# A change to a kernel

A Trainium2 kernel in raw Bass. Each change is traced through the code before it is run; then its result is given, and at the end why.

## The inputs

From the reference program:

~~~python
kernel_name = 'mk_adaln_ffn_d2_seqx_r4_fc2c5a'
~~~

The reference program's inputs, by name, type and shape:

~~~text
x: float32 [128, 64, 256]
cond_1024: float32 [128, 256]
L0_cond_W: float32 [256, 512]
L0_cond_b: float32 [256]
L0_cond_alpha: float32 [256]
L0_ffn_clip_x: float32 [1]
L0_ffn_clip_down: float32 [1]
L0_ffn_w_gate: float32 [704, 256]
L0_ffn_w_up: float32 [704, 256]
L0_ffn_w_down: float32 [256, 704]
L1_cond_w_q: float32 [256, 256]
L1_cond_b_q: float32 [256]
L1_cond_w_k: float32 [256, 256]
L1_cond_b_k: float32 [256]
L1_cond_w_v: float32 [256, 256]
L1_cond_b_v: float32 [256]
L1_cond_w_o: float32 [256, 256]
L1_cond_b_o: float32 [256]
L1_cond_w_f1: float32 [256, 1024]
L1_cond_b_f1: float32 [1024]
L1_cond_w_f2: float32 [1024, 256]
L1_cond_b_f2: float32 [256]
L1_cond_w_ada: float32 [256, 1536]
L1_cond_b_ada: float32 [1536]
L1_ffn_weight: float32 [256, 256]
L1_ffn_bias: float32 [256]
~~~

## The kernel

This version passes the check below. Parts that the changes do not touch are left out, as marked.

~~~python
import math
from contextlib import ExitStack
import numpy as np
import concourse.bass as bass
from concourse import mybir
F32 = mybir.dt.float32
BF16 = mybir.dt.bfloat16
I32 = mybir.dt.int32
ALU = mybir.AluOpType
ACT = mybir.ActivationFunctionType
AX = mybir.AxisListType
P = 128
# ... lines 13 to 23 left out
GT = GR // P
# ... lines 25 to 49 left out
    def wait(self, back=0):
# ... lines 51 to 324 left out
def recurrence(nc, dr, k):
# ... lines 326 to 329 left out
    with ctx:
# ... lines 331 to 439 left out
        def _(dve):
            def turn_x(u, i):
                dve.wait_ge(x_turned, i * U + (u + 1))
                nc.vector.tensor_copy(xt[:, u % 4, :, :], xps[u % 2][:, 0:C * P].rearrange("p (c b) -> p c b", c=C)).then_inc(xt_ready, 1)
            def turn(i, first, last):
                for u in range(U):
# ... lines 446 to 451 left out
                    if not (last and u + 2 >= U):
                        turn_x(u + 2, i)
# ... lines 454 to 465 left out
            turn_x(0, 0)
            turn_x(1, 0)
# ... lines 468 to 480 left out
    S = T // (NP // C)
# ... lines 482 to 812 left out
def norm_scales(nc, k, prefix):
    N = ROWS // P
    ctx = ExitStack()
    with ctx:
# ... lines 817 to 819 left out
        norm_sq_ready, w_ready, var_ready = m.sem("norm_sq_ready"), m.sem("w_ready"), m.sem("var_ready")
# ... lines 821 to 823 left out
        def _(act):
# ... lines 825 to 830 left out
            act.wait_ge(w_ready, 1)
# ... lines 832 to 836 left out
        def _(dve):
# ... lines 838 to 849 left out
            nc.vector.tensor_scalar(t["w"], t["d"], 1.0, None, ALU.add).then_inc(w_ready, 1)
            dve.wait_ge(w_ready, 1)
# ... lines 852 to 914 left out
def attention(nc, dr, k):
    ctx = ExitStack()
    with ctx:
# ... lines 918 to 957 left out
        S = {n: t[:, :] for n, t in sc.items()}
# ... lines 959 to 980 left out
        def from_turn(i, n):
            return not isinstance(i, int) or i >= n
        @block.sync
        def _(sp):
            def load(g):
                sp.dma_start(xf[:, :, :], row_group(k["x_dram"], g)).then_inc(s["xf_loaded"], 16)
            def turn(i):
                head, front, mid, tail = stages(i)
# ... lines 989 to 994 left out
                if mid:
# ... lines 996 to 998 left out
                if front:
# ... lines 1000 to 1009 left out
        def _(pool):
# ... lines 1011 to 1018 left out
            def norm(n):
# ... lines 1020 to 1024 left out
                if from_turn(n, 1):
# ... lines 1026 to 1028 left out
            def modulate(g):
                for c in range(C):
                    pool.wait_ge(s["utm_ready"], g * C + (c + 1))
                    pool.tensor_tensor(ut[:, c, :].rearrange("p (b t) -> p b t", t=T), utm[:, c, :].rearrange("p (b t) -> p b t", t=T),
                                       adg[:, 0, c, :].unsqueeze(2).broadcast_to([P, GB, T]), ALU.add).then_inc(s["ut_ready"], 1)
# ... lines 1034 to 1039 left out
            def turn(i):
                head, front, mid, tail = stages(i)
                if head:
# ... lines 1043 to 1056 left out
                if head:
                    modulate(i + 1)
                if front:
# ... lines 1060 to 1064 left out
                if head:
                    clip_u(i + 1)
                if mid:
# ... lines 1068 to 1073 left out
            modulate(0)
# ... lines 1075 to 1077 left out
        def _(pe):
            def turn_x(g):
                pe.wait_ge(s["xhat_ready"], (g + 1) * GT)
                if from_turn(g, 1):
                    pe.wait_ge(s["y_ready"], g * GT - 1)
                for c in range(C):
                    for j in range(GT):
                        last = nc.tensor.transpose(fA[:, c * GR + j * P:c * GR + (j + 1) * P], xhat[:, j, c * P:(c + 1) * P], k["ident"][:, :])
                last.then_inc(s["xt_ready"], 1)
            def turn_u(g):
                pe.wait_ge(s["ut_ready"], (g + 1) * C)
                if from_turn(g, 1):
# ... lines 1090 to 1094 left out
            def turn(i):
                head, front, mid, tail = stages(i)
# ... lines 1097 to 1132 left out
                if front:
                    products(0)
                for e in range(GB + 1):
                    if mid and e < GB:
                        scores(e)
                    if mid and e >= 1:
                        values(e - 1)
                    if front and e < GT - 1:
                        products(e + 1)
                    if head and e == 5:
                        turn_x(i + 1)
                if mid:
# ... lines 1145 to 1149 left out
                if head:
                    turn_u(i + 1)
                if mid:
                    pe.wait_ge(s["ot_ready"], i * C)
                if front:
# ... lines 1155 to 1157 left out
                if mid:
# ... lines 1159 to 1163 left out
                if front:
                    for b in range(C, 2 * C):
                        if mid:
                            pe.wait_ge(s["yo_ready"], i * GT - 2 * (2 * C - 1 - b))
                        turn_qk(b)
            turn_x(0)
# ... lines 1170 to 1172 left out
        def _(act):
            nc.scalar.preload_act_table_set("natural_log_exp_and_others")
            act.wait_ge(s["const_ready"], 1)
            def norms_u(g):
                act.wait_ge(s["ur_ready"], g + 1)
                for j in range(GT):
                    if from_turn(g, 1) or j:
                        act.wait_ge(s["un_ready"], g * GT + j)
                    nc.scalar.activation(junk[:, :], fB[:, j * D:(j + 1) * D], ACT.Square, accum_out=sc["un2"][:, j:j + 1]).then_inc(s["un_ready"], 1)
            def turn(i):
                head, front, mid, tail = stages(i)
                def square_y(j):
                    act.wait_ge(s["y_ready"], i * GT + (j + 1))
                    if from_turn(i, 1) or j >= 2:
# ... lines 1187 to 1193 left out
                for e in range(GB):
                    if mid:
                        exponentials(e)
                    if front and e < GT:
                        square_y(e)
                    if tail and e == 0:
                        for j in range(GT):
                            act.wait_ge(s["a_ready"], (i - 2) * GT + (j + 1))
                            if from_turn(i, 3) or j:
# ... lines 1203 to 1207 left out
                    if front and e == 5:
# ... lines 1209 to 1212 left out
                if mid:
# ... lines 1214 to 1216 left out
                if head:
                    norms_u(i + 1)
                if mid:
                    for j in range(GT):
                        act.wait_ge(s["yo_ready"], (i - 1) * GT + (j + 1))
                        if from_turn(i, 2) or j:
                            act.wait_ge(s["yn_ready"], (i - 1) * GT + j)
                        nc.scalar.activation(junk2[:, :], yo[:, j, :], ACT.Square, accum_out=sc["yn2"][:, j:j + 1]).then_inc(s["yn_ready"], 1)
                if front:
# ... lines 1226 to 1233 left out
        def _(dve):
# ... lines 1235 to 1237 left out
            def gather(g):
                if from_turn(g, 1):
                    dve.wait_ge(s["ut_ready"], g * C)
                nc.vector.tensor_copy(adg[:, :, :, :], k["adat"][:, 0:2, :, bass.ds(g * GB, GB)]).then_inc(s["adg_ready"], 1)
            def modulate(g):
                dve.wait_ge(s["adg_ready"], g + 1)
                dve.wait_ge(s["xt_ready"], g + 1)
                for c in range(C):
                    nc.vector.tensor_tensor(utm[:, c, :].rearrange("p (b t) -> p b t", t=T), fA[:, c * GR:(c + 1) * GR].rearrange("p (b t) -> p b t", t=T),
                                            adg[:, 1, c, :].unsqueeze(2).broadcast_to([P, GB, T]), ALU.mult).then_inc(s["utm_ready"], 1)
            def turn(i):
                head, front, mid, tail = stages(i)
                def gated():
# ... lines 1251 to 1256 left out
                    for j in range(GT):
                        dve.wait_ge(s["a_ready"], (i - 2) * GT + (j + 1))
                        if from_turn(i, 3) or j:
# ... lines 1260 to 1262 left out
                def product(j):
                    dst = (fA, fB)[j % 2]
                    if j == 0:
                        dve.wait_ge(s["su_ready"], i + 1)
                        if mid:
# ... lines 1268 to 1282 left out
                def moved():
                    dve.wait_ge(s["mob_ready"], i - 1)
                    if from_turn(i, 3):
# ... lines 1286 to 1291 left out
                def moments():
                    for j in range(GT):
                        dve.wait_ge(s["x1_ready"], (i - 2) * GT + (j + 1))
                        if from_turn(i, 3):
# ... lines 1296 to 1304 left out
                if head:
                    gather(i + 1)
                if front:
# ... lines 1308 to 1310 left out
                if front:
# ... lines 1312 to 1315 left out
                if mid:
                    output(0)
                if front:
# ... lines 1319 to 1323 left out
                if mid:
                    output(1)
                if front:
# ... lines 1327 to 1331 left out
                if head:
                    modulate(i + 1)
# ... lines 1334 to 1338 left out
                if mid:
# ... lines 1340 to 1343 left out
                if front:
# ... lines 1345 to 1356 left out
                if mid:
# ... lines 1358 to 1362 left out
            gather(0)
            modulate(0)
# ... lines 1365 to 1367 left out
def mlp(nc, dr, k, out):
    ctx = ExitStack()
    with ctx:
# ... lines 1371 to 1380 left out
        gb = m.sb("gb", [P, GT, D])
        xb = m.sb("xb", [P, GT, D])
        x2 = m.sb("x2", [P, GT, D])
        q0 = m.sb("q0", [P, GT, D])
        q1 = m.sb("q1", [P, GT, D])
        xd = m.sb("xd", [P, GT, D])
        xdt = m.sb("xdt", [P, C, GR])
        xin = m.sb("xin", [P, GT, D])
        first = m.sb("first", [P, P])
        res = m.sb("res", [P, GT, D])
        junk = [m.sb(f"junk{n}", [P, D], BF16) for n in range(5)]
        bmax = m.sb("bmax", [P, GT * NBLK])
        brec = m.sb("brec", [P, GT * NBLK])
        stf = m.sb("stf", [P, GT, 2])
        adg = m.sb("adg", [P, 2, C, GB])
        xs = m.sb("xs", [P, GT, 2])
        consts = m.sb("consts", [P, 2, GT])
        sc = {n: m.sb("s_" + n, [P, GT]) for n in ("un2", "tu", "su", "quad", "t1", "s1", "yn2", "ty", "sy", "an2", "xa", "n2", "rn", "n", "e", "num", "den", "th", "k", "A", "B")}
        S = {n: t[:, :] for n, t in sc.items()}
        fT = m.ps("fT", [P, 1024])
        fW = m.ps("fW", [P, GT, 512])
        fM = m.ps("fM", [P, 1024])
        names = ("xf_loaded", "xb_loaded", "gb_loaded", "xin_loaded", "stored", "pool_start", "const_ready", "pool_front", "pool_quad", "pool_mid", "pool_tail",
                 "stf_ready", "adg_ready", "xs_ready", "xhat_ready", "xt_ready", "utm_ready", "ut_ready", "urp_ready", "ur_ready",
                 "un_ready", "su_ready", "w_ready", "prod_ready", "quad_ready", "s1_ready", "y2_ready", "yn_ready", "sy_ready",
                 "a_ready", "an_ready", "xa_ready", "n_ready", "e_ready", "mob_ready", "ab_ready", "x2_ready", "bmax_ready", "scale_ready",
                 "brec_ready", "v_ready", "step_ready", "pow_ready", "up_ready", "grid_ready", "xd_ready", "xdp_ready", "xdt_ready",
                 "mx_ready", "res_ready")
        s = {n: m.sem(n) for n in names}
        block = ctx.enter_context(nc.Block())
        def turns(eng, turn):
            for i in (0, 1, 2, 3):
                turn(i)
            with eng.Fori(4, NG - 2) as i:
                turn(i)
            for i in (NG - 2, NG - 1, NG, NG + 1, NG + 2):
                turn(i)
        def stages(i):
            if not isinstance(i, int):
                return True, True, True, True, True
            return i < NG - 1, i < NG, 1 <= i <= NG, 2 <= i <= NG + 1, i >= 3
        def from_turn(i, n):
            return not isinstance(i, int) or i >= n
        def x1_group(g):
            return k["x1"][:, bass.ds(g * GT, GT), :]
        @block.sync
        def _(sp):
            def load(g):
                sp.dma_start(xf[:, :, :], x1_group(g)).then_inc(s["xf_loaded"], 16)
            def turn(i):
                head, front, mid, quant, tail = stages(i)
                if not isinstance(i, int) or i < NG - 2:
                    sp.wait_ge(s["xhat_ready"], (i + 2) * GT)
                    load(i + 2)
                if front:
                    if from_turn(i, 1):
                        sp.wait_ge(s["xa_ready"], i * GT)
                    sp.dma_start(xb[:, :, :], x1_group(i)).then_inc(s["xb_loaded"], 16)
                    for h in range(2):
                        sp.dma_start(gb[h * T:(h + 1) * T, :, :], gate_rows(k["g_dram"][1], i, h)).then_inc(s["gb_loaded"], 16)
                if tail:
                    sp.wait_ge(s["res_ready"], (i - 2) * C)
                    sp.dma_start(row_group(out, i - 3), res[:, :, :]).then_inc(s["stored"], 16)
                if quant:
                    sp.dma_start(xin[:, :, :], row_group(k["x_dram"], i - 2)).then_inc(s["xin_loaded"], 16)
            load(0)
            sp.wait_ge(s["xhat_ready"], GT)
            load(1)
            turns(sp, turn)
            sp.wait_ge(s["stored"], 16 * NG)
        @block.gpsimd
        def _(pool):
            start = Chain(pool, s["pool_start"])
            start.do(pool.memset(first[:, :], 0.0))
            start.do(pool.memset(first[0:1, :], 1.0))
            start.do(pool.memset(consts[:, 0, :], -0.5))
            start.do(pool.memset(consts[:, 1, :], -1.0))
            pool.memset(sc["e"][:, 0:1], 0.0).then_inc(s["const_ready"], 1)
            def blocks(t):
                return t[:, :, :].rearrange("p j (n q) -> p (j n) q", q=BLK)
            def spread(t):
                return t[:, :].unsqueeze(2).broadcast_to([P, GT * NBLK, BLK])
            def modulate(g):
                for c in range(C):
                    pool.wait_ge(s["utm_ready"], g * C + (c + 1))
                    pool.tensor_tensor(ut[:, c, :].rearrange("p (b t) -> p b t", t=T), utm[:, c, :].rearrange("p (b t) -> p b t", t=T),
                                       adg[:, 0, c, :].unsqueeze(2).broadcast_to([P, GB, T]), ALU.add).then_inc(s["ut_ready"], 1)
            def clip_u(g):
                reached = known(pool, (g + 1) * GT)
                pool.wait_ge(s["const_ready"], 1)
                pool.wait_ge(s["un_ready"], reached)
                ps = PoolScalars(nc, Chain(pool, s["pool_front"], g * 2), consts, s["const_ready"])
                ps.clip_scale(S["su"], S["un2"], S["tu"], s["su_ready"])
            def turn(i):
                head, front, mid, quant, tail = stages(i)
                if quant:
                    pool.wait_ge(s["brec_ready"], i - 1)
                    pool.tensor_tensor(blocks(q0), blocks(x2), spread(brec), ALU.mult).then_inc(s["v_ready"], 1)
                if mid:
                    ps = PoolScalars(nc, Chain(pool, s["pool_tail"], (i - 1) * 17), consts, s["const_ready"])
                    reached = known(pool, i * GT)
# ... lines 1482 to 1487 stand in the diff
                    pool.wait_ge(s["xa_ready"], rows)
                    pool.wait_ge(s["xs_ready"], group)
                    ps.mobius(S, S["xa"], xs[:, :, 0], xs[:, :, 1], s["mob_ready"])
                    assert ps.c.n == 17
                if front:
                    pool.wait_ge(s["quad_ready"], (i + 1) * GT)
                    pool.wait_ge(s["su_ready"], i + 1)
                    ps = PoolScalars(nc, Chain(pool, s["pool_quad"], i * 4), consts, s["const_ready"])
                    ps.tt(S["t1"], S["quad"], S["su"], ALU.mult)
# ... lines 1497 to 1504 stand in the diff
                        pool.wait_ge(s["xdp_ready"], i - 2)
                    pool.tensor_tensor(blocks(xd), blocks(q0), spread(bmax), ALU.mult).then_inc(s["xd_ready"], 1)
                if head:
                    clip_u(i + 1)
                if front:
                    reached = known(pool, (i + 1) * GT)
                    pool.wait_ge(s["const_ready"], 1)
                    pool.wait_ge(s["yn_ready"], reached)
                    ps = PoolScalars(nc, Chain(pool, s["pool_mid"], i * 2), consts, s["const_ready"])
                    ps.clip_scale(S["sy"], S["yn2"], S["ty"], s["sy_ready"])
            modulate(0)
            clip_u(0)
            turns(pool, turn)
        @block.tensor
        def _(pe):
            def turn_x(g):
                pe.wait_ge(s["xhat_ready"], (g + 1) * GT)
                if from_turn(g, 1):
                    pe.wait_ge(s["ur_ready"], g * C)
                    pe.wait_ge(s["un_ready"], g * GT)
                for c in range(C):
                    for j in range(GT):
                        last = nc.tensor.transpose(fT[:, c * GR + j * P:c * GR + (j + 1) * P], xhat[:, j, c * P:(c + 1) * P], k["ident"][:, :])
                last.then_inc(s["xt_ready"], 1)
            def turn_u(g):
                pe.wait_ge(s["ut_ready"], (g + 1) * C)
                for j in range(GT):
                    for c in range(C):
                        last = nc.tensor.transpose(fT[:, j * D + c * P:j * D + (c + 1) * P], ut[:, c, j * P:(j + 1) * P], k["ident"][:, :])
                last.then_inc(s["urp_ready"], 1)
            def turn(i):
                head, front, mid, quant, tail = stages(i)
                if tail:
                    pe.wait_ge(s["xd_ready"], i - 2)
                    if from_turn(i, 4):
                        pe.wait_ge(s["res_ready"], (i - 3) * C)
                    for c in range(C):
                        for j in range(GT):
                            last = nc.tensor.transpose(fM[:, c * GR + j * P:c * GR + (j + 1) * P], xd[:, j, c * P:(c + 1) * P], k["ident"][:, :])
                    last.then_inc(s["xdp_ready"], 1)
                if front:
# ... lines 1546 to 1557 stand in the diff
                        nc.tensor.matmul(fM[:, j * D:(j + 1) * D], first[:, :], k["bmx"][:, :], start=True, stop=False)
                        for c in range(C):
                            last = nc.tensor.matmul(fM[:, j * D:(j + 1) * D], xdt[:, c, j * P:(j + 1) * P], k["wmt"][:, c, :], start=False, stop=(c == C - 1))
                        if j % 2:
                            last.then_inc(s["mx_ready"], 1)
                if head:
                    turn_u(i + 1)
            pe.wait_ge(s["const_ready"], 1)
            turn_x(0)
            turn_u(0)
            turns(pe, turn)
        @block.scalar
        def _(act):
            nc.scalar.preload_act_table_set("natural_log_exp_and_others")
            act.wait_ge(s["const_ready"], 1)
            def norm(g):
                act.wait_ge(s["xf_loaded"], (g + 1) * 16)
                act.wait_ge(s["stf_ready"], g + 1)
                if from_turn(g, 1):
                    act.wait_ge(s["xt_ready"], g)
                for j in range(GT):
                    nc.scalar.activation(xhat[:, j, :], xf[:, j, :], ACT.Identity, bias=stf[:, j, 1:2], scale=stf[:, j, 0:1]).then_inc(s["xhat_ready"], 1)
            def norms_u(g):
                act.wait_ge(s["urp_ready"], g + 1)
                if from_turn(g, 1):
                    act.wait_ge(s["quad_ready"], g * GT)
                for c in range(C):
                    nc.scalar.activation(ur[:, 2 * c:2 * c + 2, :], fT[:, c * 512:(c + 1) * 512].rearrange("p (j d) -> p j d", j=2), ACT.Copy).then_inc(s["ur_ready"], 1)
                for j in range(GT):
                    if from_turn(g, 1) or j:
                        act.wait_ge(s["un_ready"], g * GT + j)
                    nc.scalar.activation(junk[0][:, :], fT[:, j * D:(j + 1) * D], ACT.Square, accum_out=sc["un2"][:, j:j + 1]).then_inc(s["un_ready"], 1)
            def turn(i):
                head, front, mid, quant, tail = stages(i)
                if tail:
                    act.wait_ge(s["xdp_ready"], i - 2)
                    for c in range(C):
                        nc.scalar.activation(xdt[:, c, :], fM[:, c * GR:(c + 1) * GR], ACT.Copy).then_inc(s["xdt_ready"], 1)
                if head:
                    norm(i + 1)
                if mid:
                    for j in range(GT):
                        act.wait_ge(s["a_ready"], (i - 1) * GT + (j + 1))
                        if from_turn(i, 2) or j:
                            act.wait_ge(s["an_ready"], (i - 1) * GT + j)
                        nc.scalar.activation(junk[1][:, :], a[:, j, :], ACT.Square, accum_out=sc["an2"][:, j:j + 1]).then_inc(s["an_ready"], 1)
                    act.wait_ge(s["n_ready"], i)
                    nc.scalar.activation(S["e"], S["n"], ACT.Exp, scale=-2.0).then_inc(s["e_ready"], 1)
                if head:
                    norms_u(i + 1)
                if front:
                    for j in range(GT):
                        act.wait_ge(s["y2_ready"], i * GT + (j + 1))
                        if from_turn(i, 1) or j:
                            act.wait_ge(s["yn_ready"], i * GT + j)
                        nc.scalar.activation(junk[2][:, :], y2[:, j, :], ACT.Square, accum_out=sc["yn2"][:, j:j + 1]).then_inc(s["yn_ready"], 1)
            norm(0)
            norms_u(0)
            turns(act, turn)
        @block.vector
        def _(dve):
            def scales_of(n):
                nc.vector.tensor_copy(stf[:, :, :], k["ln"][:, bass.ds(n * GT, GT), :]).then_inc(s["stf_ready"], 1)
            def flat(t):
                return t[:, :, :].rearrange("p j d -> p (j d)")
            def gather(g):
                if from_turn(g, 1):
                    dve.wait_ge(s["ut_ready"], g * C)
                nc.vector.tensor_copy(adg[:, :, :, :], k["adat"][:, 2:4, :, bass.ds(g * GB, GB)]).then_inc(s["adg_ready"], 1)
            def modulate(g):
                dve.wait_ge(s["adg_ready"], g + 1)
                dve.wait_ge(s["xt_ready"], g + 1)
                for c in range(C):
                    nc.vector.tensor_tensor(utm[:, c, :].rearrange("p (b t) -> p b t", t=T), fT[:, c * GR:(c + 1) * GR].rearrange("p (b t) -> p b t", t=T),
                                            adg[:, 1, c, :].unsqueeze(2).broadcast_to([P, GB, T]), ALU.mult).then_inc(s["utm_ready"], 1)
            def turn(i):
                head, front, mid, quant, tail = stages(i)
                if quant:
                    dve.wait_ge(s["mob_ready"], i - 1)
                    for j in range(GT):
                        nc.vector.tensor_scalar(ab[:, j, :], a[:, j, :], sc["B"][:, j:j + 1], None, ALU.mult).then_inc(s["ab_ready"], 1)
                    for j in range(GT):
                        dve.wait_ge(s["ab_ready"], (i - 2) * GT + (j + 1))
                        nc.vector.scalar_tensor_tensor(x2[:, j:j + 1, :], k["x1"][:, bass.ds((i - 2) * GT + j, 1), :], sc["A"][:, j:j + 1],
                                                       ab[:, j:j + 1, :], ALU.mult, ALU.add).then_inc(s["x2_ready"], 1)
                    dve.wait_ge(s["x2_ready"], (i - 1) * GT)
                    if from_turn(i, 3):
                        dve.wait_ge(s["xd_ready"], i - 2)
                    nc.vector.tensor_reduce(out=bmax[:, :], in_=x2[:, :, :].rearrange("p j (n q) -> p (j n) q", q=BLK), axis=AX.X, op=ALU.max,
                                            apply_absolute_value=True).then_inc(s["bmax_ready"], 1)
                    dve.wait_ge(s["bmax_ready"], i - 1)
                    nc.vector.tensor_scalar(bmax[:, :], bmax[:, :], 1.0 / FP6_MAX, 1e-30, ALU.mult, ALU.max).then_inc(s["scale_ready"], 1)
                    dve.wait_ge(s["scale_ready"], i - 1)
                    nc.vector.reciprocal(brec[:, :], bmax[:, :]).then_inc(s["brec_ready"], 1)
                if mid:
                    nc.vector.tensor_copy(xs[:, :, :], k["sq"][:, bass.ds((i - 1) * GT, GT), :]).then_inc(s["xs_ready"], 1)
                    dve.wait_ge(s["sy_ready"], i)
                    dve.wait_ge(s["gb_loaded"], i * 32)
                    dve.wait_ge(s["xb_loaded"], i * 16)
                    for j in range(GT):
                        nc.vector.scalar_tensor_tensor(a[:, j, :], y2[:, j, :], sc["sy"][:, j:j + 1], gb[:, j, :], ALU.mult, ALU.mult).then_inc(s["a_ready"], 1)
                    for j in range(GT):
                        dve.wait_ge(s["a_ready"], (i - 1) * GT + (j + 1))
                        if from_turn(i, 2) or j:
# ... lines 1662 to 1667 stand in the diff
                        dve.wait_ge(s["w_ready"], i * GT + (j + 1))
                        nc.vector.scalar_tensor_tensor(prod[:, j, :], fW[:, j, :], sc["su"][:, j:j + 1], k["bg"][:, :], ALU.mult, ALU.add).then_inc(s["prod_ready"], 1)
                    dve.wait_ge(s["ur_ready"], (i + 1) * C)
                    for j in range(GT):
                        dve.wait_ge(s["prod_ready"], i * GT + (j + 1))
                        if from_turn(i, 1) or j:
# ... lines 1674 to 1682 stand in the diff
                if quant:
                    dve.wait_ge(s["v_ready"], i - 1)
                    nc.vector.tensor_scalar(flat(q1).bitcast(I32), flat(q0).bitcast(I32), 0x7F800000, None, ALU.bitwise_and).then_inc(s["pow_ready"], 1)
                    dve.wait_ge(s["pow_ready"], i - 1)
                    nc.vector.tensor_scalar(flat(q1), flat(q1), 1.0, GRID_ROUND, ALU.max, ALU.mult).then_inc(s["step_ready"], 1)
                    dve.wait_ge(s["step_ready"], i - 1)
                    nc.vector.tensor_tensor(flat(q0), flat(q0), flat(q1), ALU.add).then_inc(s["up_ready"], 1)
                    dve.wait_ge(s["up_ready"], i - 1)
                    nc.vector.tensor_tensor(flat(q0), flat(q0), flat(q1), ALU.subtract).then_inc(s["grid_ready"], 1)
                if front:
                    dve.wait_ge(s["s1_ready"], i + 1)
                    for j in range(GT):
                        nc.vector.scalar_tensor_tensor(y2[:, j, :], prod[:, j, 0:D], sc["s1"][:, j:j + 1], k["b2"][:, :], ALU.mult, ALU.add).then_inc(s["y2_ready"], 1)
                if tail:
                    for h in range(2):
                        dve.wait_ge(s["mx_ready"], (i - 3) * 2 + (h + 1))
                        if h == 0:
                            dve.wait_ge(s["xin_loaded"], (i - 2) * 16)
                            if from_turn(i, 4):
                                dve.wait_ge(s["stored"], (i - 3) * 16)
                        nc.vector.tensor_tensor(res[:, 2 * h:2 * h + 2, :], fM[:, h * 512:(h + 1) * 512].rearrange("p (j d) -> p j d", j=2),
                                                xin[:, 2 * h:2 * h + 2, :], ALU.add).then_inc(s["res_ready"], 1)
            scales_of(0)
            gather(0)
            modulate(0)
            dve.wait_ge(s["xhat_ready"], GT)
            scales_of(1)
            turns(dve, turn)
def build(nc, dr, out):
    ctx = ExitStack()
    with ctx:
        def keep(name, shape, dt=F32):
            return ctx.enter_context(nc.sbuf_tensor("k_" + name, shape, dt))
        N = ROWS // P
        k = {
            "ident": keep("ident", [P, P]),
            "bqkv": keep("bqkv", [P, 3 * D]), "bo": keep("bo", [P, D]), "b2": keep("b2", [P, D]), "bmx": keep("bmx", [P, D]),
            "bg": keep("bg", [P, 2 * D]),
            "bb": keep("bb", [P, 1]),
            "wqkv": keep("wqkv", [P, C, 3 * D]), "wo": keep("wo", [P, C, D]),
            "w12g": keep("w12g", [P, C, 2 * D]),
            "wmt": keep("wmt", [P, C, D]),
            "adat": keep("adat", [P, 4, C, B]),
            "mask": keep("mask", [P, 2]),
            "mv": keep("mv", [P, N, 2]), "sq": keep("sq", [P, N, 2]), "ln": keep("ln", [P, N, 2]),
            "g_dram": nc.dram_tensor("g_rows", (2, B, D), F32, kind="Internal").ap(),
            "d_dram": nc.dram_tensor("d_scales", (D,), F32, kind="Internal").ap(),
            "x_dram": nc.dram_tensor("x_rows", (B, T, D), F32, kind="Internal").ap(),
        }
        with ExitStack() as layer0:
            def keep0(name, shape, dt=F32):
                return layer0.enter_context(nc.sbuf_tensor("k_" + name, shape, dt))
            k.update({
                "identb": keep0("identb", [P, P], BF16),
                "wgt": keep0("wgt", [P, 2, C, IC * P], BF16), "wdt": keep0("wdt", [P, IC, D], BF16),
                "wscale": keep0("wscale", [P, 2 * IC]), "wxscale": keep0("wxscale", [P, 2 * IC]), "uscale": keep0("uscale", [P, IC]),
                "dscale": keep0("dscale", [P, D]), "xscale": keep0("xscale", [P, 1]), "xinv": keep0("xinv", [P, 1]), "hinv": keep0("hinv", [P, 1]),
                "clips": keep0("clips", [P, 2]), "csig": keep0("csig", [P, 2]), "rmax": keep0("rmax", [P, 8]),
                "b0": keep0("b0", [P, C]), "leak": keep0("leak", [P, C]),
                "w0t": keep0("w0t", [P, 2 * C, D]), "condt": keep0("condt", [P, C, P]),
            })
            prepare(nc, dr, k)
            with ExitStack() as later:
                k["xq"] = later.enter_context(nc.sbuf_tensor("k_xq", [P, C, B, T], BF16))
                with nc.sbuf_tensor("k_hs", [P, C, ROWS], F32) as hs:
                    k["hs"] = hs
                    recurrence(nc, dr, k)
                    quantise_states(nc, dr, k)
                hidden_max(nc, dr, k)
                ffn(nc, dr, k)
        norm_scales(nc, k, "n1_")
        with nc.sbuf_tensor("k_x1", [P, N, D], F32) as x1:
            k["x1"] = x1
            attention(nc, dr, k)
            norm_scales(nc, k, "n2_")
            mlp(nc, dr, k, out)
_INS = ["x", "cond_1024", "L0_cond_W", "L0_cond_b", "L0_cond_alpha", "L0_ffn_clip_x", "L0_ffn_clip_down", "L0_ffn_w_gate",
        "L0_ffn_w_up", "L0_ffn_w_down", "L1_cond_w_q", "L1_cond_b_q", "L1_cond_w_k", "L1_cond_b_k", "L1_cond_w_v", "L1_cond_b_v",
        "L1_cond_w_o", "L1_cond_b_o", "L1_cond_w_f1", "L1_cond_b_f1", "L1_cond_w_f2", "L1_cond_b_f2", "L1_cond_w_ada",
        "L1_cond_b_ada", "L1_ffn_weight", "L1_ffn_bias"]
# ... lines 1763 to 1777 left out
~~~

## The check

Each version is built for the chip and then run in the instruction-level simulator with its race detector on. The run must end, and the outputs must be finite and agree with the reference within bounds. A version can fail by a data race, a semaphore race, a deadlock, NaN or inf, wrong values, a read of memory that it has not written, or a refusal by the build. The simulator fills memory that was never written with NaN and refuses most reads of bytes that still belong to an earlier tile.

## Change 1, to the kernel above

~~~diff
--- before.py
+++ after.py
@@ -1482,6 +1482,9 @@
                     pool.wait_ge(s["const_ready"], 1)
                     pool.wait_ge(s["an_ready"], reached)
                     ps.mobius_norm(S, S["an2"], s["n_ready"])
+                if head:
+                    modulate(i + 1)
+                if mid:
                     group, rows = known(pool, i), known(pool, i * GT)
                     pool.wait_ge(s["const_ready"], 1)
                     pool.wait_ge(s["e_ready"], group)
@@ -1497,8 +1500,6 @@
                     ps.ts(S["t1"], S["t1"], k["bb"][:, 0:1], 0.0, ALU.add, ALU.add)
                     ps.clip_scale(S["s1"], S["t1"], S["t1"], s["s1_ready"])
                     assert ps.c.n == 4
-                if head:
-                    modulate(i + 1)
                 if quant:
                     pool.wait_ge(s["grid_ready"], i - 1)
                     if from_turn(i, 3):
@@ -1546,12 +1547,13 @@
                     pe.wait_ge(s["ut_ready"], (i + 1) * C)
                     if from_turn(i, 1):
                         pe.wait_ge(s["prod_ready"], i * GT)
-                    for j in range(GT):
+                for j in range(GT):
+                    if head and j == 2:
+                        turn_x(i + 1)
+                    if front:
                         for c in range(C):
                             last = nc.tensor.matmul(fW[:, j, :], ut[:, c, j * P:(j + 1) * P], k["w12g"][:, c, :], start=(c == 0), stop=(c == C - 1))
                         last.then_inc(s["w_ready"], 1)
-                if head:
-                    turn_x(i + 1)
                 if tail:
                     pe.wait_ge(s["xdt_ready"], (i - 2) * C)
                     for j in range(GT):
@@ -1662,6 +1664,9 @@
                             dve.wait_ge(s["xa_ready"], (i - 1) * GT + j)
                         nc.vector.tensor_tensor_reduce(out=junk[3][:, :], in0=a[:, j, :], in1=xb[:, j, :], scale=1.0, scalar=0.0,
                                                        op0=ALU.mult, op1=ALU.add, accum_out=sc["xa"][:, j:j + 1]).then_inc(s["xa_ready"], 1)
+                if head:
+                    gather(i + 1)
+                    modulate(i + 1)
                 if front:
                     dve.wait_ge(s["su_ready"], i + 1)
                     for j in range(GT):
@@ -1674,9 +1679,6 @@
                             dve.wait_ge(s["quad_ready"], i * GT + j)
                         nc.vector.tensor_tensor_reduce(out=junk[4][:, :], in0=prod[:, j, D:], in1=ur[:, j, :], scale=1.0, scalar=0.0,
                                                        op0=ALU.mult, op1=ALU.add, accum_out=sc["quad"][:, j:j + 1]).then_inc(s["quad_ready"], 1)
-                if head:
-                    gather(i + 1)
-                    modulate(i + 1)
                 if not isinstance(i, int) or i < NG - 2:
                     dve.wait_ge(s["xhat_ready"], (i + 2) * GT)
                     scales_of(i + 2)
~~~

### Trace

1. Hunks in order.
 - Pool, first hunk: `modulate(i + 1)` now sits inside the mid work, between `mobius_norm` and the wait on `e_ready`. It touches `utm`, `adg[:, 0]`, `ut`, `utm_ready` and `ut_ready`.
 - Pool, second hunk: the old call is removed. It stood after the front block, which waits on `quad_ready`.
 - PE: `turn_x(i + 1)` moves from after the four `fW` products to between j=1 and j=2. It touches `fT`, `xhat` and `xt_ready`.
 - DVE, fourth hunk: `gather(i + 1)` and `modulate(i + 1)` now come before the `w_ready` waits. They touch `adg`, `utm`, `fT`, `adg_ready` and `utm_ready`.
 - DVE, fifth hunk: the old calls after the `quad` reductions are removed.

2. Can the earlier `turn_x(i+1)` block for ever? It waits `xhat_ready >= (i+2)*GT`, `ur_ready >= (i+1)*C` and `un_ready >= (i+1)*GT`. With i=0 these are 8, C and 4. The last two come from the prologue `norms_u(0)`. `xhat_ready` reaches 8 from `norm(1)`, first in ACT turn 0. It needs `stf_ready` 2 (DVE prologue `scales_of(1)`), `xt_ready` 1 (`turn_x(0)`) and `xf_loaded` 32. For a middle trip i=5, `norms_u(5)` runs in ACT turn 4 and waits `quad_ready` 20, produced in DVE turn 4. Nothing here depends on products j=2,3 of turn i, so no cycle arises on PE.

3. Can Pool and DVE block on each other? Pool `modulate(i+1)` waits `utm_ready`. DVE reaches it after the quant part (`mob_ready >= i-1`, `xd_ready >= i-2`, both from Pool's preceding turns) and the mid part (`sy_ready >= i`, from Pool turn i-1). `gather(i+1)` waits `ut_ready >= (i+1)*C`, which Pool `modulate(i)` gave one turn earlier. The `e_ready` that Pool now awaits later needs only `n_ready`, issued before the moved call. At the last head turn, i=NG-2, the same counts hold; from NG-1 head is false on every engine. No deadlock is visible.

4. Is `fT` safe? `turn_x(i+1)` overwrites what `norms_u(i)` read, and the `ur_ready` and `un_ready` waits close that. DVE's earlier reads of `fT` for group i preceded `utm_ready`, then `ut_ready`, then `turn_u(i)`. `turn_u(i+1)` waits `ut_ready >= (i+2)*C`, so it follows the new DVE reads. `fT` stays ordered, and the products go to `fW`, a separate PSUM tensor.

5. Are `adg` and `utm` safe? `gather(i+1)` overwrites `adg` after `ut_ready >= (i+1)*C`, so Pool has finished with both `adg[:, 0]` and `utm` for group i. DVE then waits `adg_ready >= i+2`. Pool's read of `adg` follows through `utm_ready`. Closed.

6. Who still reads `ut` when Pool rewrites it? The products read `ut[:, c, j * P:(j + 1) * P]` for j=0..3, and `ut` is indexed without any group, so group i+1 lands on the same bytes as group i. Its allocation is in left-out lines, but every access uses this one name with no slot index.
 Turn 0 on PE: products j=0,1 increment `w_ready` to 2; `turn_x(1)` sets `xt_ready` to 2; then products j=2,3 read `ut` for group 0.
 Turn 0 on DVE: `gather(1)` waits `ut_ready >= C`, already met. `modulate(1)` waits `adg_ready` 2 and `xt_ready` 2, then writes `utm` and raises `utm_ready` to C+1. No `w_ready` wait precedes it.
 Turn 0 on Pool: quant and mid are false, so `modulate(1)` is the first work. It waits `utm_ready >= C+1` and writes all of `ut[:, 0, :]`, including columns 256 to 511 that products j=2,3 read.

7. Does another wait close this? Earlier, `xt_ready` came after all products; the Trainium skill's TensorE page says matmuls start and complete in program order, so that count covered every read of `ut`. Pool also stood behind `quad_ready >= (i+1)*GT`, which followed `prod_ready` and `w_ready`. Both protections are gone at once. For middle trip i=5, Pool additionally waits `an_ready` up to 20, which concerns group 4 and not PE's products of group 5. So no semaphore links products j=2,3 to the Pool write, on any trip.

8. Remaining places: `prod` is written after the quad reductions of the preceding turn as before, and `fW` reuse is held by `prod_ready >= i*GT`. The Pool chain count is not changed by `modulate`, which uses no chain, so `assert ps.c.n == 17` is unaffected. Operand kinds are unchanged: Pool still reads only SBUF.

9. Weighing: the unordered pair is PE reading `ut` for j=2,3 against Pool writing `ut` for the next group, present from turn 0. Depending on timing the values could also go wrong, but the missing order exists on every schedule and the race detector should meet it first. The forecast is a data race on `ut`.

Verdict before the run: it fails with a data race (chance of passing: 3 in 100).

### Result

The version failed with a data race.

~~~text
RaceCondition: Single-core race (core 0)
WRITE(m_ut) without proper synchronization with prior op READ(m_ut) which is PE instruction #4243, but this WRITE is only synchronized with PE instructions through #4242.
Prior Instruction I-7247 :  PE Matmult out=[dt.float32@m_fW_set+1024:[[2048, 128], [1, 512]]] in=[dt.float32@k_w12g_set:[[1024, 128], [1, 512]], dt.float32@m_ut_set+256:[[1024, 128], [1, 128]]] start_tensor_calc=True stop_tensor_calc=False tile_size=(128, 128) tile_position=(0, 0) 
Current Instruction I-6545 :  PL TensorTensor wait:S[m_utm_ready]>=3 out=[dt.float32@m_ut_set:[[1024, 128], [1, 512]]] in=[dt.float32@m_utm_set:[[1024, 128], [1, 512]], dt.float32@m_adg_set:[[32, 128], [1, 8], [0, 64]]] op=AluOpType.add  update:S[m_ut_ready]++1
~~~

## Trying a fix

Steps 6 and 7 found this fault. `m_ut_set+256` into `m_fW_set+1024` is product j=2; the writer's `m_utm_ready>=3` is C+1 in turn 0. Pool needs the full `w_ready` count of turn i before rewriting `ut`; waiting there keeps every moved call in place.

~~~diff
--- before.py
+++ after.py
@@ -1484,4 +1484,5 @@
                     ps.mobius_norm(S, S["an2"], s["n_ready"])
                 if head:
+                    pool.wait_ge(s["w_ready"], (i + 1) * GT)
                     modulate(i + 1)
                 if mid:
~~~

The wait covers all four products and, by PE order, the older `turn_u(i)` reads. It cannot close a cycle: PE's turn i up to `w_ready` needs only Pool results of turn i-1, and the next `w_ready` increment follows the new `ut_ready`. The moved `gather`, `modulate` and `turn_x` keep their guards. What remains is a hidden ordering in left-out helpers or one more register value on Pool, both unlikely. Chance of passing: 90 in 100.

The patched version passed the check.

The run confirms that the added wait closes the reported race without a deadlock; the patched version was not run on a chip. It cures the fault and keeps every moved call. It gives up the overlap of Pool's adds into `ut` with products j=2,3. The mid work placed behind `modulate(i + 1)`, with its wait on `e_ready`, now also stands behind `w_ready`. No other printed place needs the same mend.

## Why change 1 failed

A tile with a single buffer may be rewritten once a count has been awaited that is reached only after its last read has ended, directly or through a chain of other engines' waits. The rule comes from the message and the code; the Trainium skill's architecture page adds that engines are ordered by semaphores alone and calls unsynced access a real hazard, so a chip could read group 1 data in group 0's products (not run).

Before the change, the late `xt_ready`, the DVE `w_ready` waits ahead of `modulate` and Pool's `quad_ready` wait each covered these reads.

The trace in hindsight. The forecast of the trace was right. Step 6 decided it, and step 7 showed that both the late `xt_ready` and the `quad_ready` wait were gone. Step 7 counts only these two protections. There was a third: the old DVE `modulate(i + 1)` stood after all the `w_ready` waits of turn i, so `utm_ready` itself covered the reads of `ut`. The message confirms that `ut` is one buffer, the doubt left by its unseen allocation.

Step 3 has a side remark without its ground: "needs only `n_ready`". In ACT's turn the `Exp` also stands behind `norm(i + 1)`, with its `xf_loaded`, `stf_ready` and `xt_ready` waits, and behind the `a_ready` waits, but ACT has passed all of these before it gives the `an_ready` count that Pool awaits ahead of `n_ready`. For `norm(i + 1)` the `xt_ready` count is i+1, met by the previous `turn_x`, so the step's finding of no cycle stands. It holds for the patched version too, which passed with one more Pool wait.

To carry over. When a producer's call moves ahead of its consumer's loop on a single-buffered tile, check that the next write still waits, itself or through other engines' waits, for a count raised after the last read. Here the signal (`xt_ready`), the DVE `modulate` that passes it on and the writer (Pool `modulate`) all moved, and any one of the old positions had covered the reads.
